# A change to a kernel

A Trainium2 kernel in raw Bass. Each change is traced through the code before it is run; then its result is given, and at the end why.

## The inputs

From the reference program:

~~~python
kernel_name = 'mk_perceiver_d2_seqx_r4_1e10bf'
~~~

The reference program's inputs, by name, type and shape:

~~~text
x: float32 [8, 64, 256]
ctx_1024: float32 [8, 1601, 256]
L0_xattn_Wq: float32 [256, 256]
L0_xattn_Wk: float32 [256, 256]
L0_xattn_Wv: float32 [256, 256]
L0_xattn_Wo: float32 [256, 256]
L0_attn_Wq: float32 [256, 256]
L0_attn_Wk: float32 [256, 256]
L0_attn_Wv: float32 [256, 256]
L0_attn_Wo: float32 [256, 256]
L0_attn_bo: float32 [256]
L0_ffn_Wg: float32 [256, 256]
L0_ffn_bg: float32 [256]
L0_ffn_We: float32 [8, 256, 256]
L0_ffn_be: float32 [8, 256]
L1_xattn_Wq: float32 [256, 256]
L1_xattn_bq: float32 [256]
L1_xattn_Wk: float32 [256, 256]
L1_xattn_bk: float32 [256]
L1_xattn_Wv: float32 [256, 256]
L1_xattn_bv: float32 [256]
L1_xattn_Wo: float32 [256, 256]
L1_xattn_bo: float32 [256]
L1_attn_A: float32 [64, 64]
L1_attn_B: float32 [64, 256]
L1_attn_C: float32 [256, 64]
L1_attn_gamma: float32 [256]
L1_attn_beta: float32 [256]
L1_ffn_router_gate: float32 [8, 256]
L1_ffn_w_gate: float32 [8, 1024, 256]
L1_ffn_router_up: float32 [8, 256]
L1_ffn_w_up: float32 [8, 1024, 256]
L1_ffn_router_down: float32 [8, 1024]
L1_ffn_w_down: float32 [8, 256, 1024]
~~~

## The kernel

This version passes the check below. Parts that the changes do not touch are left out, as marked.

~~~python
from contextlib import ExitStack
import concourse.bass as bass
import numpy as np
from concourse import mybir
F32 = mybir.dt.float32
F16 = mybir.dt.float16
U32 = mybir.dt.uint32
ALU = mybir.AluOpType
ACT = mybir.ActivationFunctionType
AX = mybir.AxisListType
P = 128
D = 256
KC = D // P
B = 8
G = 2 * B
NQ = 64
T = B * NQ
TT = T // P
H = 16
DH = D // H
NP = H // 2
S = 1601
KT = -(-S // P)
HALF = (S + 1) // 2
E = 8
# ... lines 26 to 28 left out
BANK = 512
SIDE = 64
SQUARE = 32
PARTS = 4
VW = DH + 1
GROUPS = H // 4
W_SCALE = 256.0
M_SCALE = 64.0
# ... lines 37 to 43 left out
V_TILES = [range(2 * v, min(2 * v + 2, KT)) for v in range((KT + 1) // 2)]
K_UNITS, V_UNITS = 8, len(V_TILES)
# ... lines 46 to 85 left out
X = [(0, e, 0, 2) for e in range(E)] + [(0, e, 2, 3) for e in range(E)] + [(1, e, 0, 2) for e in range(2)] + \
# ... lines 87 to 111 left out
def events(g, k):
    at = KT * g + k
# ... lines 114 to 122 left out
    for t in range(TT):
        found += [(name, int(name[0] == "q"), t) for name in MID.get(at - KT * (2 * t + 2) - MID_START, [])]
    for t in range(TT - 1):
        ticks = SSM if t < 2 else SSM_THIRD
        found += [(name, 1, t) for name in ticks.get(at - KT * (B + 2 * t + 2) - MID_START, [])]
# ... lines 128 to 133 left out
def scores_first(units):
    at = units.index("S")
    if at and units[at - 1][0] in "KNV":
        return units[:at - 1] + ["S", units[at - 1]] + units[at + 1:]
# ... lines 138 to 140 left out
def has_unit(name, g):
    return name in ("S", "W") or 0 <= round_of(name, g) < G
# ... lines 143 to 146 left out
            "m": 18 + 3 * t}[name[0]]
def place(name, prologue):
    if name[0] in "KNV":
        return int(name[1:]) % 2 if prologue else int(name in SECOND_BANK)
    return 3 if prologue and name[0] == "P" and int(name[1:]) % 2 else 2
# ... lines 152 to 159 stand in the diff
    if name[:2] == "f_" and name[2:].isdigit():
        return "f_r", 8 * t + 2 * int(name[2:]) + 2
    if name[:2] == "s_" and name[2:].isdigit():
        return "scan", 7 * t + int(name[2:]) + 2
    return {"out": ("x_added", TT * layer + t + 1), "a_v": ("a_v", t + 1), "a_qk": ("a_qk", t + 1),
            "a_e": ("a_exp", t + 1), "a_w": ("a_wT", t + 1), "a_z": ("a_z", t + 1), "a_x": ("a_added", t + 1),
            "f_gate": ("f_m", t + 1), "q_make": ("q32_done", TT * layer + t + 1), "s_u": ("scan", 7 * t + 1),
            "s_y": ("gelu", t + 1), "r_logits": ("lgm_in", t + 1), "power": ("am_pow", t + 1)}.get(name)
# ... lines 168 to 174 stand in the diff
        last[at] = read_by(name, r)
    before["q_turn", 0, 0], before["q_make", 0, 0] = None, event_read_by("q_turn", 0, 0)
# ... lines 177 to 183 stand in the diff
                last[at] = read_by(name, r)
            for event in events(g, k):
                if event_read_by(*event):
                    before[event] = last[3]
                    last[3] = event_read_by(*event)
# ... lines 189 to 194 left out
def pairs_and_quarter(i):
    return NP // 2 * (i // NP) + i % 2, i % NP // 2
# ... lines 197 to 202 left out
def build(nc, d, out):
    with ExitStack() as ctx:
        def sb(stack, name, shape, dt=F32):
            return stack.enter_context(nc.sbuf_tensor(name, shape, dt))
        sems = {}
        def sem(name):
            if name not in sems:
                sems[name] = ctx.enter_context(nc.semaphore(name))
            return sems[name]
        def need(eng, name, value):
            if value > 0:
                eng.wait_ge(sem(name), value)
# ... lines 215 to 219 left out
        for i in range(2):
            wkh.append(sb(ctx, f"wkh{i}", [P, KC, D], F16))
            wkl.append(sb(ctx, f"wkl{i}", [P, KC, D], F16))
            wvh.append(sb(ctx, f"wvh{i}", [P, KC, D], F16))
            wvl.append(sb(ctx, f"wvl{i}", [P, KC, D], F16))
# ... lines 225 to 231 stand in the diff
        half = sb(ctx, "half", [P, 1])
        table = sb(ctx, "table", [P, 1])
        bT = sb(ctx, "bT", [P, KC, N])
        cT = sb(ctx, "cT", [N, D])
        rw = sb(ctx, "rw", [P, KC, 2, E])
# ... lines 237 to 245 left out
        SM_IOTA, SM_MIX, SM_HEAD = 2, 10, 18
        with ExitStack() as s:
            am = sb(s, "am", [N, 6, 2, N])
        fb = sb(ctx, "fb", [P, E * D], F16)
        ones16 = sb(ctx, "ones16", [P, P], F16)
        fb32 = sb(ctx, "fb32", [P, E * D // P])
        fbp = sb(ctx, "fbp", [P, 2, E * D // P], F16)
        xn = sb(ctx, "xn", [P, D])
        xnT = sb(ctx, "xnT", [P, KC, P])
        xh = sb(ctx, "xh", [P, KC, P], F16)
        xl = sb(ctx, "xl", [P, KC, P], F16)
# ... lines 257 to 301 left out
        with ExitStack() as s:
            xch.append(sb(s, "xch0", [P, E, KC, T], F16))
            xcl.append(sb(s, "xcl0", [P, E, KC, T], F16))
        aw = sb(ctx, "aw", [P, 4, KC, D])
        wg = sb(ctx, "wg", [P, KC, D])
        fwh = sb(ctx, "fwh", [P, KC, E * D], F16)
        fwl = sb(ctx, "fwl", [P, KC, E * D], F16)
# ... lines 309 to 311 left out
        ks = [sb(ctx, "ks0", [P, NP, S], F16)]
        with ExitStack() as s:
            xch.append(sb(s, "xch1", [P, E, KC, T], F16))
            xcl.append(sb(s, "xcl1", [P, E, KC, T], F16))
            wh = sb(s, "wh", [P, W_RING, KC * E * P], F16)
            wl = sb(s, "wl", [P, W_RING, KC * E * P], F16)
        ks.append(sb(ctx, "ks1", [P, NP, S], F16))
        ch, cl = [sb(ctx, "ch0", [P, KC, S], F16)], [sb(ctx, "cl0", [P, KC, S], F16)]
        kh = sb(ctx, "kh", [P, 2, S], F16)
        kl = sb(ctx, "kl", [P, 2, S], F16)
        k32 = sb(ctx, "k32", [P, 2, QW])
        ch.append(sb(ctx, "ch1", [P, KC, S], F16))
        cl.append(sb(ctx, "cl1", [P, KC, S], F16))
        with ExitStack() as s:
            ih = sb(s, "ih", [P, IT, T], F16)
            il = sb(s, "il", [P, IT, T], F16)
            i32 = sb(s, "i32", [P, 2, T])
            sg = sb(s, "sg", [P, 3, T])
            ldT = sb(s, "ldT", [E, T])
        c32 = [c32a[:, 0, :], c32a[:, 1, :], c32b[:, 0, :], c32b[:, 1, :]]
        v = sb(ctx, "v", [P, KT, H, VW])
        p32 = sb(ctx, "p32", [P, PRING, H * NQ])
        qcur = [sb(ctx, f"qcur{i}", [P, NP, NQ], F16) for i in range(2)]
# ... lines 335 to 341 stand in the diff
        ps = ctx.enter_context(nc.psum_tensor("ps", [P, 8, BANK], F32))
        flat = ps[:, :, :].rearrange("p b c -> p (b c)")
        slot = [flat[:, 2048:2560], flat[:, 2560:3072], flat[:, 3072:4096], flat[:, 1024:2048]]
        mid = ps[:, 3, :]
        pvb = ps[:, 2, 0:GROUPS * NQ].rearrange("p (g q) -> p g q", g=GROUPS)
# ... lines 347 to 350 left out
        def scaled_by_act(i):
            return X_BOTH <= i < len(X) and i % 2 == 1
# ... lines 353 to 363 left out
        def heads_by_dim(q):
            return q.rearrange("p (a c) -> p c a", a=H).unsqueeze(3).broadcast_to([P, DH, H, 4])
        @block.sync
        def _(sp):
            def load(dst, src, name):
                sp.dma_start(dst, src).then_inc(sem(name), 16)
            def load_ctx(n):
# ... lines 371 to 373 left out
                load(c32[ctx_slot(n)][:, 0:w], d["ctxT"][b, :, kc, k0:k0 + w], f"ctx_in{ctx_slot(n)}")
            def load_stage(z):
                if z == STAGE_JOBS - 1:
                    return
                need(sp, "stage_lo", 1 if z == 1 else z - 1 if z > 2 else 0)
# ... lines 379 to 382 left out
                load(stage[stage_at(z)][:, :], src, f"stage_in{stage_at(z)}")
            def store_expert_bias():
                sp.wait_ge(sem("stage_lo"), STAGE_JOBS)
                for n in range(2):
                    load(d["fbparts"][n].rearrange("(p c) -> p c", p=P), fbp[:, n, :], "fb_out")
                sp.wait_ge(sem("fb_out"), 32)
                sp.wait_ge(sem("fb_clear"), 1)
                for n in range(2):
                    load(fb[64 + 32 * n:65 + 32 * n, :], d["fbparts"][n:n + 1, :], "fb_in")
            def restack(r, mt):
                sp.wait_ge(sem("klo_done"), K_UNITS * r + 4 * mt + 4)
                need(sp, "main_mm", 2 * KT * (r - 1) if r > 1 else 0)
                for j in range(4):
                    for n, part in enumerate((kh, kl, kh)):
                        load(ks[r % 2][n + 1:P:PARTS, 4 * mt + j, :], part[32 * j:32 * j + 32, mt, :], f"stacked{mt}")
            def load_queries(r):
                layer, b = r // B, r % B
                sp.wait_ge(sem("q_out"), 48 * (TT * layer + b // 2 + 1))
                need(sp, "main_mm", 2 * KT * (r - 1) if r > 1 else 0)
                if r == 0:
# ... lines 403 to 409 stand in the diff
                need(sp, "p_mm", 2 * NP * (r - 1) if r > 1 else 0)
                load(qbcur[r % 2][:, :, :, :], d["qbscratch"][layer, :, b, :, :, :], f"qbcur_in{r % 2}")
            def store_queries(layer, t):
                sp.wait_ge(sem("ql_done"), TT * layer + t + 1)
                sp.wait_ge(sem("qb_ready"), TT * layer + t + 1)
                for part, q in enumerate((qh, ql)):
                    load(d["qscratch"][layer, part, :, P * t:P * t + P].rearrange("(m p) q -> p m q", m=2), q[:, :, :],
                         "q_out")
                load(d["qbscratch"][layer, :, 2 * t:2 * t + 2, :, :, :],
                     qb[:, :, :, :, :, :].rearrange("p b m w h q -> p b m w (h q)"), "q_out")
            def store_parts(b):
                sp.wait_ge(sem("clo_done"), 4 * b + 4)
                for part, c in enumerate((ch, cl)):
                    load(d["cparts"][b, part], c[b % 2][:, :, :], f"parts_stored{b % 2}")
            def load_parts(r, h):
# ... lines 425 to 427 left out
                sp.wait_ge(sem("v_mm"), V_UNITS * (r - 2) + (4 if h == 0 else V_UNITS))
                need(sp, f"parts_in{h}", 32 * b)
                for part, c in enumerate((ch, cl)):
                    load(c[u][:, :, k0:k0 + w], d["cparts"][b, part, :, :, k0:k0 + w], f"parts_in{h}")
            def event(name, layer, t):
                if name == "q_store":
                    store_queries(layer, t)
                elif name == "a_v":
                    sp.wait_ge(sem("a_v"), t + 1)
                    for n in range(2):
                        load(d["scratch"][2 * t + n].rearrange("h s c -> s h c"),
                             a_v[NQ * n:NQ * n + NQ, :].rearrange("s (h c) -> s h c", h=H), "scratch_out")
# ... lines 440 to 461 left out
            for g in range(G):
                for k in range(KT):
# ... lines 464 to 497 left out
                    if (g, k) == (G - 1, 1):
                        sp.wait_ge(sem("main_mm"), 2 * KT * (G - 1))
# ... lines 500 to 509 left out
        def _(pool):
            def load(dst, src, name):
                pool.dma_start(dst, src).then_inc(sem(name), 16)
            def inverse_root(i):
                pool.wait_ge(sem("var_ready"), i + 1)
                nc.gpsimd.tensor_tensor(rstd[:, :], ve[:, :], half[:, :], ALU.pow).then_inc(sem("rstd_ready"), 1)
# ... lines 516 to 520 left out
            def scale_tokens(i):
                r, e, t0, t1 = X[i]
                if i == 0:
                    pool.wait_ge(sem("k_mm"), K_UNITS * B)
                    pool.wait_ge(sem("v_mm"), V_UNITS * B)
                pool.wait_ge(sem("cmb_done"), t1)
                need(pool, "xcT_mm", i - 1)
                for t in range(t0, t1):
                    ins = nc.gpsimd.tensor_scalar(xg[:, i % 2, t - t0, :], xm[:, t, :], cmb[:, TT * r + t, e:e + 1], None,
                                                  ALU.mult)
                ins.then_inc(sem(f"xg_ready{i % 2}"), 1)
            def event(name, layer, t):
# ... lines 533 to 535 left out
                elif name == "x":
                    if t + 2 < len(X) and t + 2 not in (X_THIRD, X_THIRD + 1) and not scaled_by_act(t + 2):
# ... lines 538 to 544 left out
            nc.gpsimd.memset(half[:, :], -0.5).then_inc(sem("half_ready"), 1)
            nc.gpsimd.memset(qcur[0][:, :, :], 0.0)
            nc.gpsimd.memset(qcur[1][:, :, :], 0.0).then_inc(sem("qcur_zero"), 1)
            load(small[:, :], d["small"], "const_in")
            load(bias[:, :, :], d["bias"], "const_in")
            load(rows[:, :, :], d["rows"][:, 0:4, :], "const_in")
# ... lines 551 to 556 stand in the diff
            load(rdw[:, :, :], d["rdw"], "rw_in")
            pool.wait_ge(sem("half_ready"), 1)
            inverse_root(0)
            nc.gpsimd.memset(v[:, :, :, DH:VW], 1.0).then_inc(sem("v_ones"), 1)
            for ku in range(8):
# ... lines 562 to 564 left out
            for g in range(G):
                for k in range(KT):
                    for name in STEP_UNITS[k]:
                        if name[0] in "KN" and has_unit(name, g):
# ... lines 569 to 581 left out
        def _(pe):
            def mm(o, lhsT, rhs, start, stop, shared=False):
                return nc.tensor.matmul(o, lhsT, rhs, start=start, stop=stop, skip_group_check=shared)
# ... lines 585 to 593 left out
            def k_unit(r, ku, o):
# ... lines 595 to 598 left out
                for kc in range(KC):
                    for n, (a, c) in enumerate(((wkh, ch), (wkh, cl), (wkl, ch))):
                        last = mm(o[:, 0:w], a[layer][:, kc, mt * P:mt * P + P], c[u][:, kc, k0:k0 + w],
                                  kc == 0 and n == 0, kc == KC - 1 and n == 2)
                last.then_inc(sem("k_mm"), 1)
            def v_unit(r, vu, o):
                layer, u = r // B, r % 2
                input_ready(r, int(P * (V_TILES[vu][-1] + 1) > HALF))
                for i, kt in enumerate(V_TILES[vu]):
                    n = TILE_ROWS[kt]
                    for kc in range(KC):
                        for m, (c, w) in enumerate(((ch, wvh), (ch, wvl), (cl, wvh))):
                            last = mm(o[0:n, D * i:D * i + D], c[u][:, kc, P * kt:P * kt + n], w[layer][:, kc, :],
                                      kc == 0 and m == 0, kc == KC - 1 and m == 2)
                last.then_inc(sem("v_mm"), 1)
            def p_unit(r, i, o):
# ... lines 615 to 619 left out
                elif i == 0:
                    pe.wait_ge(sem(f"qbcur_in{r % 2}"), 16 * ((r + 1) // 2))
                pe.wait_ge(sem("khi_done"), K_UNITS * r + 4 * mt + quarter + 1)
                for n in range(2):
                    rr = slice(SIDE * n, SIDE * n + SIDE)
# ... lines 625 to 655 stand in the diff
                need(pe, "exp_done", 2 * KT * g + 2 * k)
                for j in range(NP):
                    for side in range(2):
                        rr = slice(SIDE * side, SIDE * side + SIDE)
                        last = mm(ps[0:n, side, NQ * j:NQ * j + NQ], ks[u][rr, j, P * k:P * k + n], qcur[u][rr, j, :],
                                  True, True)
                        if j == NP - 1:
                            last.then_inc(sem("main_mm"), 1)
            def weigh(g, k):
                n, buf = TILE_ROWS[k], (KT * g + k) % PRING
                if k == 0:
                    need(pe, "oT_done", g)
                if k % 2 == 0:
                    pe.wait_ge(sem("v_done"), V_UNITS * g + k // 2 + 1)
                pe.wait_ge(sem("exp_done"), 2 * KT * g + 2 * k + 2)
                for gr in range(GROUPS):
                    for c in range(4):
                        h = 4 * gr + c
                        at = BANK * (h % 2) + NQ * (h // 2)
                        last = mm(pvb[32 * c:32 * c + VW, gr, :], v[0:n, k, h, :], p32[0:n, buf, at:at + NQ],
                                  k == 0 and gr == 0, k == KT - 1, True)
                last.then_inc(sem("pv_mm"), 1)
            def project(o, lhsT, rhs):
                for kc in range(KC):
                    last = mm(o, lhsT[kc], rhs[kc], kc == 0, kc == KC - 1)
                return last
            def transpose_tokens(i):
                r, e, t0, t1 = X[i]
                if i == 0:
                    pe.wait_ge(sem("max_done"), 2 * NP * G)
                    pe.wait_ge(sem("row_done"), G)
                elif i == X_SECOND:
                    pe.wait_ge(sem("exp_done"), 2 * KT * G)
# ... lines 689 to 695 left out
            def gate_part(n, e, t0, t1):
                if e == 0 and t0 == 0:
                    pe.wait_ge(sem("wlo_done"), n + 1)
                    if n == 0:
                        pe.wait_ge(sem("v_done"), V_UNITS * G)
                if n == 0:
                    pe.wait_ge(sem("xcl_ready"), X.index((0, e, t0, t1)) + 1)
# ... lines 703 to 709 left out
            def event(name, layer, t):
# ... lines 711 to 735 left out
                elif name == "power":
# ... lines 737 to 741 left out
                    mm(mid[0:N, N:2 * N], am[:, t, 0, :], am[:, t, 1, :], True, True).then_inc(sem("am_mm"), 1)
# ... lines 743 to 755 left out
                elif name == "a_w":
# ... lines 757 to 760 left out
                    nc.tensor.transpose(mid[:, D:D + P], a_mT[:, :], ident[:, :]).then_inc(sem("a_w_mm"), 1)
# ... lines 762 to 764 left out
                elif name == "a_x":
                    mm(mid[:, D:2 * D], a_m[:, :], a_z[:, :], True, True).then_inc(sem("a_x_mm"), 1)
# ... lines 767 to 769 left out
                elif name[:2] == "f_":
# ... lines 771 to 777 left out
                    mm(mid[:, :], ones16[64:97, :], fb[64:97, c], True, False)
                    for kc in range(KC):
                        for n, (a, w) in enumerate(((xh, fwh), (xh, fwl), (xl, fwh))):
                            last = mm(mid[:, :], a[:, kc, :], w[:, kc, c], False, kc == KC - 1 and n == 2)
# ... lines 782 to 785 left out
                elif name == "s_y":
                    mm(mid[:, 0:D], st_s[:, :, :].rearrange("n b q -> n (b q)"), cT[:, :], True,
                       True).then_inc(sem("y_mm"), 1)
                elif name[:2] == "s_":
                    i = int(name[2:])
                    mm(mid[0:N, 0:2 * (NQ - (1 << i))], am[:, i, 1, :], st_s[:, :, 0:NQ - (1 << i)], True,
                       True).then_inc(sem("scan_mm"), 1)
                elif name == "r_logits":
                    pe.wait_ge(sem("rw_in"), 32)
                    project(mid[:, 0:2 * E], xT, [rw[:, kc, :, :].rearrange("p r e -> p (r e)") for kc in range(KC)])\
                        .then_inc(sem("r_mm"), 1)
            pe.wait_ge(sem("ident_in"), 16)
            for name in PROLOGUE_UNITS:
# ... lines 799 to 812 stand in the diff
                        elif name == "W" and k > 1:
                            for kt in WEIGH_AT[k]:
                                weigh(g, kt)
                        elif name == "W":
                            for kt in WEIGH_AT[k] if g else ():
# ... lines 818 to 838 left out
            def router_down(it):
                pe.wait_ge(sem("inter"), it + 1)
                last = mm(ps[0:E, 1, :], rdw[:, it, :], i32[:, it % 2, :], it == 0, it == IT - 1)
                last.then_inc(sem("rd_mm"), 1)
            for w in range(GATES, 2 * IT):
# ... lines 844 to 847 left out
                for e in range(E):
                    if w == GATES:
                        pe.wait_ge(sem("xcl_ready"), X.index((1, e, 2, 4)) + 1)
# ... lines 851 to 863 left out
            for e in range(E):
# ... lines 865 to 871 left out
                for t in range(TT):
                    o = down_place(e, t)
                    for it in range(IT):
                        c = slice(D * it, D * it + D)
                        for n, (a, b_) in enumerate(((ih, wh), (ih, wl), (il, wh))):
                            last = mm(o, a[:, it, P * t:P * t + P], b_[:, w % W_RING, c], it == 0 and n == 0,
# ... lines 878 to 883 left out
        def _(act):
            def split_stage(z):
# ... lines 886 to 888 left out
                if z < 2:
                    w = s[:, :].rearrange("p (k w c) -> p k w c", k=KC, w=2)
                    nc.scalar.activation(wkh[z][:, :, :], w[:, :, 0, :], ACT.Copy, scale=W_SCALE)
                    ins = nc.scalar.activation(wvh[z][:, :, :], w[:, :, 1, :], ACT.Copy, scale=W_SCALE)
                elif z < 6:
                    ins = nc.scalar.activation(fwh[:, (z - 2) // 2, 1024 * (z % 2):1024 * (z % 2) + 1024], s[:, :],
                                               ACT.Copy, scale=W_SCALE)
                else:
                    ins = nc.scalar.activation(fbp[:, 0, :], fb32[:, :], ACT.Copy, scale=W_SCALE)
                ins.then_inc(sem("stage_hi"), 1)
            def split_ctx(n):
                g, i, s = n // 4, n % 4, ctx_slot(n)
                h, kc, u = i // 2, i % 2, g % 2
                k0, w = HALVES[h]
                act.wait_ge(sem(f"ctx_in{s}"), 16 * ctx_loads(n))
                need(act, "v_mm", V_UNITS * (g - 2) + (4 if h == 0 else V_UNITS))
                need(act, f"parts_stored{u}", 32 * (g // 2))
# ... lines 906 to 912 stand in the diff
                    need(act, "klo_done", K_UNITS * r + i - 1)
                    need(act, f"stacked{mt}", 16 * 12 * r)
                    how = dict(scale=1 / W_SCALE)
                    func = ACT.Copy
# ... lines 917 to 920 left out
                elif letter == "V" and layer == 0:
                    kts = V_TILES[i]
                    n = TILE_ROWS[kts[0]]
                    act.wait_ge(sem("v_mm"), V_UNITS * r + i + 1)
                    need(act, "pv_mm", KT * (r - 1) + kts[-1] + 1)
# ... lines 926 to 940 stand in the diff
                for side in range(2):
                    act.wait_ge(sem("main_mm"), 2 * step + side + 1)
                    nc.scalar.activation(p32[0:n, step % PRING, BANK * side:BANK * side + BANK], ps[0:n, side, :],
                                         ACT.Exp, scale=DH ** -0.5).then_inc(sem("exp_done"), 1)
            def split_w(w):
                act.wait_ge(sem(f"w_in{w % 3}"), 16 * (w // 3 + 1))
                if w == 0:
                    for mt in range(2):
                        act.wait_ge(sem(f"stacked{mt}"), 16 * 12 * G)
                    act.wait_ge(sem("p_mm"), 2 * NP * G)
                    act.wait_ge(sem("klo_done"), K_UNITS * G)
                    act.wait_ge(sem("v_mm"), V_UNITS * G)
                elif w >= W_RING:
                    unit = w - W_RING
                    act.wait_ge(sem("gu_mm"), min(unit + 1, 2 * IT))
                    need(act, "d_mm", unit + 1 - 2 * IT)
                nc.scalar.activation(wh[:, w % W_RING, :], w32[:, w % 3, :], ACT.Copy, scale=W_SCALE)\
                   .then_inc(sem("whi_done"), 1)
            def split_tokens(i):
                r, e, t0, t1 = X[i]
# ... lines 961 to 964 left out
                if r == 1:
                    act.wait_ge(sem("main_mm"), 2 * KT * G)
                o = ps[:, token_bank(i), :].rearrange("p (k c) -> p k c", k=KC)[:, :, 0:P * (t1 - t0)]
                nc.scalar.activation(xch[r][:, e, :, P * t0:P * t1], o, ACT.Copy).then_inc(sem("xch_ready"), 1)
                if scaled_by_act(i + 2):
                    r, e, t0, t1 = X[i + 2]
                    act.wait_ge(sem("cmb_done"), t1)
                    for t in range(t0, t1):
                        ins = nc.scalar.activation(xg[:, i % 2, t - t0, :], xm[:, t, :], ACT.Copy,
                                                   scale=cmb[:, TT * r + t, e:e + 1])
                    ins.then_inc(sem(f"xg_ready{i % 2}"), 1)
            def event(name, layer, t):
                if name.endswith("_turn"):
# ... lines 978 to 981 left out
                    if name == "f_turn":
                        act.wait_ge(sem("xnT_ready"), m + 1)
                        nc.scalar.activation(xh[:, :, :], xnT[:, :, :], ACT.Copy).then_inc(sem("xh_ready"), 1)
                elif name == "q_make":
# ... lines 986 to 988 left out
                    for mt in range(2):
                        o = mid[:, P * mt:P * mt + P]
                        if layer:
                            ins = nc.scalar.activation(q32[:, mt, :], o, ACT.Identity, bias=bias[:, 0, mt:mt + 1])
                        else:
                            ins = nc.scalar.activation(q32[:, mt, :], o, ACT.Copy)
                    ins.then_inc(sem("q32_done"), 1)
                    act.wait_ge(sem("q32_done"), q + 1)
                    need(act, "q_out", 48 * q)
                    nc.scalar.activation(qh[:, :, :], q32[:, :, :], ACT.Copy).then_inc(sem("qh_done"), 1)
                elif name == "q_mask" and layer:
                    for n in range(4):
                        ins = nc.scalar.activation(qb[:, :, :, n // 2, n % 2, :],
                                                   qh[:, :, :].rearrange("p m (b q) -> p b m q", b=2), ACT.Copy,
                                                   scale=small[:, SM_HEAD + n:SM_HEAD + n + 1])
                    ins.then_inc(sem("qb_ready"), 1)
                elif name == "stage":
                    split_stage(t)
                elif name == "power":
                    act.wait_ge(sem("am_mm"), t + 1)
                    nc.scalar.activation(am[:, t + 1, :, :], mid[0:N, 0:2 * N].rearrange("p (w c) -> p w c", w=2),
                                         ACT.Copy).then_inc(sem("am_pow"), 1)
                elif name == "a_qk":
# ... lines 1012 to 1015 left out
                    nc.scalar.activation(a_k[:, :], mid[:, D:2 * D], ACT.Copy).then_inc(sem("a_qk"), 1)
# ... lines 1017 to 1020 left out
                elif name == "a_w":
                    act.wait_ge(sem("a_w_mm"), t + 1)
                    nc.scalar.activation(a_wT[:, :, :], mid[:, 0:D].rearrange("p (k c) -> p k c", k=KC), ACT.Copy)
                    nc.scalar.activation(a_m[:, :], mid[:, D:D + P], ACT.Copy).then_inc(sem("a_wT"), 1)
# ... lines 1025 to 1028 left out
                elif name[:2] == "f_" and name[2:].isdigit():
# ... lines 1030 to 1032 left out
                    for n in range(2):
                        q = 8 * t + 2 * i + n
                        need(act, "f_add", q - 3)
                        nc.scalar.activation(f_y[:, q % 4, :], mid[:, D * n:D * n + D], ACT.Relu,
                                             scale=f_w[:, 2 * i + n:2 * i + n + 1]).then_inc(sem("f_r"), 1)
# ... lines 1038 to 1055 left out
            act.dma_start(ident[:, :], d["ident"]).then_inc(sem("ident_in"), 16)
# ... lines 1057 to 1086 left out
            def inner(it):
                act.wait_ge(sem("gu_mm"), UNITS.index((0, it)) + 1)
                if it == 0:
                    act.wait_ge(sem("pv_mm"), KT * G)
# ... lines 1091 to 1094 left out
                nc.scalar.activation(ih[:, it, :], i32[:, it % 2, :], ACT.Copy).then_inc(sem("ihi_done"), 1)
# ... lines 1096 to 1104 left out
            nc.scalar.activation(ldT[:, :], ps[0:E, 1, :], ACT.Copy).then_inc(sem("ldT_ready"), 1)
# ... lines 1106 to 1111 left out
        def _(dve):
            chained = [0]
            def link(ins):
                chained[0] += 1
                ins.then_inc(sem("dve_chain"), 1)
                dve.wait_ge(sem("dve_chain"), chained[0])
            def stats(src):
                link(nc.vector.bn_stats(st[:, :], src))
                link(nc.vector.bn_aggr(mv[:, :], st[:, :]))
                nc.vector.tensor_scalar(ve[:, :], mv[:, 1:2], LN_EPS, None, ALU.add).then_inc(sem("var_ready"), 1)
            def norm(i, dst, src):
                dve.wait_ge(sem("rstd_ready"), i + 1)
                return nc.vector.tensor_scalar(dst, src, mv[:, 0:1], rstd[:, 0:1], ALU.subtract, ALU.mult)
            def split_stage(z):
                dve.wait_ge(sem("stage_hi"), z + 1)
                s = stage[stage_at(z)]
                if z < 2:
                    w = s[:, :].rearrange("p (k w c) -> p k w c", k=KC, w=2)
                    for n, (hi, lo) in enumerate(((wkh, wkl), (wvh, wvl))):
                        ins = nc.vector.scalar_tensor_tensor(lo[z][:, :, :], w[:, :, n, :], W_SCALE, hi[z][:, :, :],
                                                             ALU.mult, ALU.subtract)
                else:
# ... lines 1134 to 1138 left out
                    ins = nc.vector.scalar_tensor_tensor(lo, s, W_SCALE, hi, ALU.mult, ALU.subtract)
                ins.then_inc(sem("stage_lo"), 1)
            def split_ctx(n):
                g, i, s = n // 4, n % 4, ctx_slot(n)
                h, kc, u = i // 2, i % 2, g % 2
                k0, w = HALVES[h]
                dve.wait_ge(sem("chi_done"), n + 1)
                nc.vector.tensor_tensor(cl[u][:, kc, k0:k0 + w], c32[s][:, 0:w], ch[u][:, kc, k0:k0 + w],
# ... lines 1147 to 1153 stand in the diff
                    dve.wait_ge(sem("v_mm"), V_UNITS * r + i + 1)
                    need(dve, "pv_mm", KT * (r - 1) + kts[-1] + 1)
                    nc.vector.scalar_tensor_tensor(
                        v[0:n, kts[0]:kts[-1] + 1, :, 0:DH],
                        o[0:n, 0:D * len(kts)].rearrange("p (k h d) -> p k h d", h=H, d=DH), 1 / W_SCALE,
                        rows[0:n, 3, :].rearrange("p (h d) -> p h d", h=H).unsqueeze(1)
                        .broadcast_to([n, len(kts), H, DH]), ALU.mult, ALU.add).then_inc(sem("v_done"), 1)
                elif letter == "P":
# ... lines 1162 to 1180 stand in the diff
                link(nc.vector.transpose(sumsT[:, :], ps[:, 2, 0:GROUPS * NQ]))
                link(nc.vector.reciprocal(inverse[:, :], sumsT[:, DH:GROUPS * NQ:SQUARE]))
                link(nc.vector.transpose(rinv[:, :], inverse[:, :].unsqueeze(2)
                                         .broadcast_to([P, GROUPS * NQ // SQUARE, SQUARE])))
                nc.vector.tensor_tensor(oT[:, :, NQ * (r % 2):NQ * (r % 2) + NQ], pvb,
                                        rinv[:, :].rearrange("p (g q) -> p g q", g=GROUPS), ALU.mult)\
                  .then_inc(sem("oT_done"), 1)
            def split_w(w):
                dve.wait_ge(sem("whi_done"), w + 1)
                nc.vector.scalar_tensor_tensor(wl[:, w % W_RING, :], w32[:, w % 3, :], W_SCALE, wh[:, w % W_RING, :],
                                               ALU.mult, ALU.subtract).then_inc(sem("wlo_done"), 1)
            def split_tokens(i):
                r, e, t0, t1 = X[i]
# ... lines 1194 to 1197 left out
            def leading_two(which, n):
                ins = None
                for i in range(3 * TT)[which]:
                    ins = nc.vector.max(top[:, i, :], lgm[:, i, :])
                link(ins)
                for i in range(3 * TT)[which]:
                    ins = nc.vector.max_index(topi[:, i, :], top[:, i, :], lgm[:, i, :])
                link(ins)
# ... lines 1206 to 1208 left out
            def combine(which, n):
                dve.wait_ge(sem("r_exp"), n + 1)
                link(nc.vector.tensor_scalar(prt[:, which, 0:1], pr[:, which, 1:2], 1.0, None, ALU.add))
                link(nc.vector.reciprocal(pr[:, which, 0:1], prt[:, which, 0:1]))
                link(nc.vector.tensor_tensor(prt[:, which, 1:2], pr[:, which, 1:2], pr[:, which, 0:1], ALU.mult))
                for i in range(3 * TT)[which]:
                    nc.vector.tensor_scalar(cmb[:, i, :], small[:, SM_IOTA:SM_IOTA + E], topf[:, i, 0:1],
                                            pr[:, i, 0:1], ALU.is_equal, ALU.mult)
                    ins = nc.vector.tensor_scalar(cmb2[:, i, :], small[:, SM_IOTA:SM_IOTA + E], topf[:, i, 1:2],
# ... lines 1218 to 1226 left out
            def event(name, layer, t):
                xt = x[:, t % TT, :]
                if name == "out":
                    dve.wait_ge(sem("xo_mm"), TT * layer + t + 1)
                    ins = nc.vector.tensor_tensor(xt, xt, mid[:, 0:D], ALU.add)
                    ins.then_inc(sem("x_added"), 1)
# ... lines 1233 to 1255 left out
                elif name == "a_p":
# ... lines 1257 to 1259 left out
                    for n in range(2):
                        ins = nc.vector.tensor_tensor(
# ... lines 1262 to 1264 left out
                    ins.then_inc(sem("a_mT"), 1)
# ... lines 1266 to 1278 left out
                elif name == "f_gate":
# ... lines 1280 to 1282 left out
                    nc.vector.tensor_scalar(f_s[:, 0:1], f_s[:, 2:3], -1.0, None, ALU.mult).then_inc(sem("f_m"), 1)
                elif name == "f_pick":
# ... lines 1285 to 1292 left out
                    nc.vector.tensor_scalar(f_w[:, :], small[:, SM_IOTA:SM_IOTA + E], f_f[:, 0:1], f_s[:, 2:3],
                                            ALU.is_equal, ALU.mult).then_inc(sem("f_w"), 1)
# ... lines 1295 to 1306 left out
                elif name in ("q_mask", "q_store") and not layer:
                    for n in range(2) if name == "q_mask" else range(2, 4):
                        ins = nc.vector.tensor_scalar(qb[:, :, :, n // 2, n % 2, :],
                                                      qh[:, :, :].rearrange("p m (b q) -> p b m q", b=2),
                                                      small[:, SM_HEAD + n:SM_HEAD + n + 1], None, ALU.mult)
                    if name == "q_store":
                        ins.then_inc(sem("qb_ready"), 1)
                elif name in ("s_0", "s_1", "s_2", "s_3", "s_4", "s_5"):
# ... lines 1315 to 1317 left out
                    nc.vector.tensor_tensor(st_s[:, :, back:NQ], st_s[:, :, back:NQ],
                                            mid[0:N, 0:2 * (NQ - back)].rearrange("n (b q) -> n b q", b=2),
# ... lines 1320 to 1323 left out
                elif name == "g_norm":
                    link(norm(stats_index(name, layer, t), g_n[:, :], g_a[:, :]))
                    if t == 0:
                        dve.wait_ge(sem("gamma_in"), 16)
                    link(nc.vector.tensor_tensor(g_a[:, :], g_n[:, :], rows[:, 0, :], ALU.mult))
                    link(nc.vector.tensor_tensor(g_n[:, :], g_a[:, :], rows[:, 1, :], ALU.add))
                elif name == "g_parts":
                    link(nc.vector.tensor_scalar(g_f[:, :], g_n[:, :], 0.0, 0.0, ALU.mult, ALU.is_equal))
                    nc.vector.tensor_scalar(g_m[:, :], g_n[:, :], F32_MAX, None, ALU.is_gt)
                    link(nc.vector.tensor_tensor(g_z[:, :], xt, g_n[:, :], ALU.add))
                elif name == "g_clean":
                    nc.vector.copy_predicated(xt, g_f[:, :], g_z[:, :])
                    link(nc.vector.scalar_tensor_tensor(g_a[:, :], g_n[:, :], -F32_MAX, g_m[:, :], ALU.is_lt,
                                                        ALU.subtract))
                    link(nc.vector.scalar_tensor_tensor(xt, g_a[:, :], -CLAMP, xt, ALU.mult, ALU.add))
# ... lines 1339 to 1343 left out
                      .then_inc(sem("lgm_in"), 1)
                    dve.wait_ge(sem("lgm_in"), t + 1)
                    leading_two(slice(t, 2 * TT, TT), t)
                elif name == "r_pick":
                    combine(slice(t, 2 * TT, TT), t)
# ... lines 1349 to 1354 stand in the diff
            split_stage(0)
            split_ctx(0)
            split_ctx(1)
            dve.wait_ge(sem("const_in"), 64)
# ... lines 1359 to 1364 left out
            split_ctx(2)
            split_ctx(3)
            for name in PROLOGUE_UNITS:
                if name != "Q":
# ... lines 1369 to 1377 stand in the diff
            dve.wait_ge(sem("max_done"), 2 * NP)
            nc.vector.memset(pvb, 0.0).then_inc(sem("pv_clear"), 1)
            for g in range(G):
                for k in range(KT):
                    for name in STEP_UNITS[k]:
                        if name not in ("S", "W") and has_unit(name, g):
# ... lines 1384 to 1398 left out
            for it in range(IT):
# ... lines 1400 to 1403 left out
                link(nc.vector.tensor_scalar(sg[:, 1, :], sg[:, 0, :], 1.0, None, ALU.add))
                link(nc.vector.reciprocal(sg[:, 2, :], sg[:, 1, :]))
                link(nc.vector.tensor_tensor(sg[:, 1, :], sg[:, 2, :], g_ps, ALU.mult))
# ... lines 1407 to 1410 left out
                nc.vector.scalar_tensor_tensor(i32[:, it % 2, :], u_ps, 1 / (W_SCALE * W_SCALE), sg[:, 1, :],
                                               ALU.mult, ALU.mult).then_inc(sem("inter"), 1)
# ... lines 1413 to 1424 left out
            for e in range(E):
# ... lines 1426 to 1430 left out
                for t in range(TT):
# ... lines 1432 to 1434 left out
                    ins = nc.vector.scalar_tensor_tensor(x[:, t, :], o, cmb2[:, 2 * TT + t, e:e + 1], x[:, t, :],
                                                         ALU.mult, ALU.add)
                    if e == E - 1:
                        ins.then_inc(sem("x_final"), 1)
                if e < E - 1:
                    ins.then_inc(sem("y_added"), 1)
def lay_out(a):
# ... lines 1442 to 1445 left out
    d["ctxT"] = a["ctx_1024"].transpose(0, 2, 1).reshape(B, KC, P, S).transpose(0, 2, 1, 3)
    d["wkv"] = np.stack([np.stack([chunks(a[f"L{i}_xattn_Wk"].T), chunks(a[f"L{i}_xattn_Wv"].T)], 2) for i in range(2)])
    d["wq"] = np.stack([chunks(a[f"L{i}_xattn_Wq"].T) for i in range(2)])
    wo = np.zeros((2, 4, 2 * DH, GROUPS, D), np.float32)
    for i in range(2):
        wo[i, :, 0:DH] = a[f"L{i}_xattn_Wo"].T.reshape(GROUPS, 4, DH, D).transpose(1, 2, 0, 3)
    d["wo"] = wo.reshape(2, P, GROUPS, D)
    d["aw"] = np.stack([chunks(a[f"L0_attn_W{n}"]) for n in "qkvo"], 1)
    d["bias"] = np.stack([a["L1_xattn_bq"].reshape(2, P).T, a["L1_xattn_bk"].reshape(2, P).T], 1)
    rows = np.stack([a["L0_attn_bo"], a["L0_ffn_bg"], a["L1_xattn_bo"], a["L1_xattn_bv"], a["L1_attn_gamma"],
                     a["L1_attn_beta"]])
    d["rows"] = np.broadcast_to(rows, (P, 6, D))
# ... lines 1458 to 1460 left out
    d["am"] = np.stack([a["L1_attn_A"], a["L1_attn_A"].T], 1)
    d["bT"] = chunks(a["L1_attn_B"].T)
    d["cT"] = a["L1_attn_C"].T
    d["rw"] = np.stack([chunks(a["L1_ffn_router_gate"].T), chunks(a["L1_ffn_router_up"].T)], 2)
    d["rdw"] = chunks(a["L1_ffn_router_down"].T)
    gu = np.stack([a["L1_ffn_w_gate"], a["L1_ffn_w_up"]])
    d["wgu"] = gu.reshape(2, E, IT, P, KC, P).transpose(2, 0, 5, 4, 1, 3).reshape(2 * IT, P, KC * E * P)
    d["wd"] = a["L1_ffn_w_down"].reshape(E, D, IT, P).transpose(0, 3, 2, 1).reshape(E, P, IT * D)
    d["ident"] = np.eye(P, dtype=np.float32)
    small = np.zeros((P, 24), np.float32)
    small[:, 2:2 + E] = np.arange(E)
    for n in range(2):
        for q in range(4):
            small[:, 10 + 4 * n + q] = (np.arange(P) // NQ == n) & (np.arange(P) % 4 == q)
# ... lines 1475 to 1482 stand in the diff
    from concourse.bass_utils import run_bass_kernel_spmd
    arrays = lay_out({k: np.asarray(w) for k, w in inputs.items()})
    nc = bacc.Bacc("TRN2", target_bir_lowering=False, num_devices=1)
    d = {k: nc.dram_tensor(f"in_{k}", w.shape, mybir.dt.from_np(w.dtype), kind="ExternalInput").ap()
         for k, w in arrays.items()}
    d["scratch"] = nc.dram_tensor("scratch", (B, H, NQ, DH), F32, kind="Internal").ap()
    d["fbparts"] = nc.dram_tensor("fbparts", (2, E * D), mybir.dt.float16, kind="Internal").ap()
    d["cparts"] = nc.dram_tensor("cparts", (B, 2, P, KC, S), mybir.dt.float16, kind="Internal").ap()
    d["qscratch"] = nc.dram_tensor("qscratch", (2, 2, D, T), mybir.dt.float16, kind="Internal").ap()
    d["qbscratch"] = nc.dram_tensor("qbscratch", (2, P, B, 2, 2, 2 * NQ), mybir.dt.float16, kind="Internal").ap()
    out = nc.dram_tensor("out", (T, D), F32, kind="ExternalOutput").ap()
    build(nc, d, out.rearrange("(t p) c -> p t c", p=P))
    r = run_bass_kernel_spmd(nc, [{f"in_{k}": w for k, w in arrays.items()}], core_ids=[0])
    return r.results[0]["out"].reshape(B, NQ, D)
~~~

## The check

Each version is built for the chip and then run in the instruction-level simulator with its race detector on. The run must end, and the outputs must be finite and agree with the reference within bounds. A version can fail by a data race, a semaphore race, a deadlock, NaN or inf, wrong values, a read of memory that it has not written, or a refusal by the build. The simulator fills memory that was never written with NaN and refuses most reads of bytes that still belong to an earlier tile.

## Change 1, to the kernel above

~~~diff
--- before.py
+++ after.py
@@ -152,8 +152,7 @@
 def read_by(name, r):
     i = int(name[1:] or 0)
     return {"K": ("khi_done", K_UNITS * r + i + 1), "N": ("khi_done", K_UNITS * r + i + 1),
-            "V": ("v_done", V_UNITS * r + i + 1), "P": ("max_done", 2 * NP * r + i + 1),
-            "T": ("row_done", r + 1)}[name[0]]
+            "V": ("v_done", V_UNITS * r + i + 1), "P": ("max_done", 2 * NP * r + i + 1)}[name[0]]
 def event_read_by(name, layer, t):
     if name.endswith("_turn"):
         return "xnT_ready", turn_index(name, layer, t) + 1
@@ -168,7 +167,7 @@
 def users_before():
     before, last = {}, {3: ("q32_done", 1)}
     for name in PROLOGUE_UNITS:
-        if name == "Q":
+        if name in ("Q", "T"):
             continue
         r, at = (1 if name[0] == "N" else 0), place(name, True)
         before[name, r] = last.get(at)
@@ -177,7 +176,7 @@
     for g in range(G):
         for k in range(KT):
             for name in STEP_UNITS[k]:
-                if name in ("S", "W") or not has_unit(name, g):
+                if name in ("S", "W", "T") or not has_unit(name, g):
                     continue
                 r, at = round_of(name, g), place(name, False)
                 before[name, r] = last.get(at)
@@ -225,7 +224,6 @@
         wq = sb(ctx, "wq", [P, KC, D])
         wo = sb(ctx, "wo", [P, GROUPS, D])
         ident = sb(ctx, "ident", [P, P])
-        ident16 = sb(ctx, "ident16", [P, P], F16)
         small = sb(ctx, "small", [P, 24])
         bias = sb(ctx, "bias", [P, 2, 2])
         rows = sb(ctx, "rows", [P, 4, D])
@@ -335,7 +333,9 @@
         qbcur = [sb(ctx, f"qbcur{i}", [P, 2, 2, P], F16) for i in range(2)]
         mpart = sb(ctx, "mpart", [P, NP, 4])
         m32 = sb(ctx, "m32", [P, NP])
-        m16 = sb(ctx, "m16", [P, NP], F16)
+        m16 = sb(ctx, "m16", [P, SQUARE], F16)
+        mT = sb(ctx, "mT", [P, SQUARE], F16)
+        at = sb(ctx, "at", [P, NP, NQ], mybir.dt.uint16)
         rinv = sb(ctx, "rinv", [P, GROUPS * NQ])
         sumsT = sb(ctx, "sumsT", [P, GROUPS * NQ])
         inverse = sb(ctx, "inverse", [P, GROUPS * NQ // SQUARE])
@@ -403,7 +403,7 @@
                     sp.wait_ge(sem("qcur_zero"), 1)
                 for n, part in enumerate((0, 0, 1)):
                     heads = d["qscratch"][layer, part, :, NQ * b:NQ * b + NQ]
-                    load(qcur[r % 2][n + 1:P:PARTS, :, :], heads.rearrange("(j i) q -> i j q", j=NP), "qcur_in")
+                    load(qcur[r % 2][n + 1:P:PARTS, :, :], heads.rearrange("(j i) q -> i j q", j=NP), f"qcur_in{r % 2}")
             def load_high_queries(r):
                 layer, b = r // B, r % B
                 sp.wait_ge(sem("q_out"), 48 * (TT * layer + b // 2 + 1))
@@ -551,6 +551,7 @@
             load(fb32[:, :], d["fb"], "const_in")
             load(wo[:, :, :], d["wo"][0], "wo0_in")
             load(am[:, 0, :, :], d["am"], "am_in")
+            load(at[:, :, :], d["at"], "at_in")
             load(bT[:, :, :], d["bT"], "ssm_in")
             load(cT[:, :], d["cT"], "ssm_in")
             load(rw[:, :, :, :], d["rw"], "rw_in")
@@ -625,31 +626,22 @@
                     last = mm(o[:, BANK * n:BANK * n + w], qbcur[r % 2][rr, mt, j0 % 2, :], kh[rr, mt, k0:k0 + w], True,
                               True)
                 last.then_inc(sem("p_mm"), 1)
-            def t_unit(r, o):
-                if r == 0:
-                    pe.wait_ge(sem("const_ready"), 1)
-                pe.wait_ge(sem("m_ready"), r + 1)
-                for j in range(NP):
-                    last = mm(o[0:1, P * j:P * j + P], m16[:, j:j + 1], ident16[:, :], True, True)
-                last.then_inc(sem("t_mm"), 1)
             def run_unit(name, r, prologue=False):
                 room(name, r)
                 letter, i = name[0], int(name[1:] or 0)
-                o = slot[place(name, prologue)]
+                o = None if letter == "T" else slot[place(name, prologue)]
                 if letter in "KN":
                     k_unit(r, i, o)
                 elif letter == "V":
                     v_unit(r, i, o)
                 elif letter == "P":
                     p_unit(r, i, o)
-                elif letter == "T":
-                    t_unit(r, o)
             def scores(g, k):
                 n, u = TILE_ROWS[k], g % 2
                 if k == 0:
                     if g < 2:
                         pe.wait_ge(sem(f"ones_in{g}"), 16)
-                    pe.wait_ge(sem("qcur_in"), 16 * 3 * (g + 1))
+                    pe.wait_ge(sem(f"qcur_in{g % 2}"), 16 * 3 * (g // 2 + 1))
                     pe.wait_ge(sem("row_done"), g + 1)
                     for mt in range(2):
                         pe.wait_ge(sem(f"stacked{mt}"), 16 * 12 * (g + 1))
@@ -799,14 +791,14 @@
                 if name == "Q":
                     event("q_turn", 0, 0)
                     event("q_make", 0, 0)
-                else:
+                elif name != "T":
                     run_unit(name, int(name[0] == "N"), True)
             pe.wait_ge(sem("const_in"), 64)
             pe.wait_ge(sem("pv_clear"), 1)
             for g in range(G):
                 for k in range(KT):
                     for name in STEP_UNITS[k]:
-                        if not has_unit(name, g):
+                        if name == "T" or not has_unit(name, g):
                             continue
                         if name == "S":
                             scores(g, k)
@@ -906,7 +898,7 @@
                 nc.scalar.activation(ch[u][:, kc, k0:k0 + w], c32[s][:, 0:w], ACT.Copy).then_inc(sem("chi_done"), 1)
             def after_unit(name, r, prologue=False):
                 letter, i, layer = name[0], int(name[1:] or 0), r // B
-                o = slot[place(name, prologue)]
+                o = None if letter == "T" else slot[place(name, prologue)]
                 if letter in "KN":
                     mt, (k0, w) = i // 4, QUARTERS[i % 4]
                     act.wait_ge(sem("k_mm"), K_UNITS * r + i + 1)
@@ -926,15 +918,6 @@
                     nc.scalar.activation(v[0:n, kts[0]:kts[-1] + 1, :, 0:DH],
                                          o[0:n, 0:D * len(kts)].rearrange("p (k h d) -> p k h d", h=H, d=DH),
                                          ACT.Copy, scale=1 / W_SCALE).then_inc(sem("v_done"), 1)
-                elif letter == "T":
-                    act.wait_ge(sem("t_mm"), r + 1)
-                    need(act, "main_mm", 2 * KT * (r - 1))
-                    act.wait_ge(sem("qcur_in"), 16 * 3 * (r + 1))
-                    for side in range(2):
-                        ins = nc.scalar.activation(qcur[r % 2][SIDE * side:SIDE * side + 1, :, :],
-                                                   o[0:1, :].rearrange("p (j s q) -> p s j q", j=NP, s=2)[:, side],
-                                                   ACT.Copy, scale=-1.0)
-                    ins.then_inc(sem("row_done"), 1)
             def exps(g, k):
                 n, step = TILE_ROWS[k], KT * g + k
                 need(act, "pv_mm", step - PRING + 1)
@@ -1147,7 +1130,7 @@
                                         ALU.subtract).then_inc(sem("clo_done"), 1)
             def after_unit(name, r, prologue=False):
                 letter, i, layer = name[0], int(name[1:] or 0), r // B
-                o = slot[place(name, prologue)]
+                o = None if letter == "T" else slot[place(name, prologue)]
                 if letter == "V" and layer == 1:
                     kts = V_TILES[i]
                     n = TILE_ROWS[kts[0]]
@@ -1162,19 +1145,22 @@
                     j0, quarter = pairs_and_quarter(i)
                     w = QUARTERS[quarter][1]
                     dve.wait_ge(sem("p_mm"), 2 * NP * r + i + 1)
-                    if i == 0:
-                        need(dve, "m32_done", r)
                     nc.vector.reduce_max(mpart[:, j0:j0 + 3:2, quarter],
                                          o.rearrange("p (b c) -> p b c", b=2)[:, :, 0:w],
                                          AX.X).then_inc(sem("max_done"), 1)
                 elif letter == "T":
                     dve.wait_ge(sem("max_done"), 2 * NP * (r + 1))
-                    need(dve, "m_ready", r)
-                    nc.vector.reduce_max(m32[:, :], mpart[:, :, :], AX.X).then_inc(sem("m32_done"), 1)
-                    dve.wait_ge(sem("m32_done"), r + 1)
-                    need(dve, "t_mm", r)
-                    nc.vector.tensor_scalar(m16[:, :], m32[:, :], 1 / M_SCALE, None, ALU.mult)\
-                      .then_inc(sem("m_ready"), 1)
+                    link(nc.vector.reduce_max(m32[:, :], mpart[:, :, :], AX.X))
+                    link(nc.vector.tensor_scalar(m16[:, 0:SQUARE:PARTS], m32[:, :], -1 / M_SCALE, None, ALU.mult))
+                    link(nc.vector.transpose(mT[:, :], m16[:, :]))
+                    if r == 0:
+                        dve.wait_ge(sem("at_in"), 16)
+                    need(dve, "main_mm", 2 * KT * (r - 1))
+                    dve.wait_ge(sem(f"qcur_in{r % 2}"), 16 * 3 * (r // 2 + 1))
+                    nc.vector.copy_predicated(qcur[r % 2][:, :, :].rearrange("p j (b q) -> p (j b) q", b=2),
+                                              at[:, :, :].rearrange("p j (b q) -> p (j b) q", b=2),
+                                              mT[:, :].unsqueeze(1).broadcast_to([P, 2 * NP, SQUARE]))\
+                      .then_inc(sem("row_done"), 1)
             def divide(r):
                 dve.wait_ge(sem("pv_mm"), KT * (r + 1))
                 need(dve, "xo_mm", r // 2)
@@ -1349,6 +1335,7 @@
                     nc.vector.nop().then_inc(sem("cmb_done"), 1)
                 elif name == "x":
                     split_tokens(t)
+            nc.vector.memset(m16[:, :], 0.0)
             dve.wait_ge(sem("x_in"), 16)
             event("q_stats", 0, 0)
             event("q_norm", 0, 0)
@@ -1369,9 +1356,6 @@
                     after_unit(name, int(name[0] == "N"), True)
                 if name in FIRST_CTX_LOW:
                     split_ctx(FIRST_CTX_LOW[name])
-                if name == "P11":
-                    dve.wait_ge(sem("ident_in"), 16)
-                    nc.vector.tensor_copy(ident16[:, :], ident[:, :]).then_inc(sem("const_ready"), 1)
             nc.vector.memset(fb[64:97, :], 0.0).then_inc(sem("fb_clear"), 1)
             nc.vector.memset(ones16[64:97, :], 1.0).then_inc(sem("ones16"), 1)
             dve.wait_ge(sem("v_ones"), 1)
@@ -1475,8 +1459,11 @@
     small[:, 18:22] = np.arange(P)[:, None] // DH % 4 == np.arange(4)
     d["small"] = small
     ones = np.zeros((2, DH, NP, S), np.float16)
-    ones[:, 0] = M_SCALE
+    ones[:, :] = M_SCALE
     d["ones"] = ones.reshape(2 * DH, NP, S)
+    p, j, half = np.ogrid[0:P, 0:NP, 0:2]
+    place_of_max = (p % PARTS == 0) & (p % SQUARE // PARTS == j) & (p // SQUARE % 2 == half)
+    d["at"] = np.repeat(place_of_max, SQUARE, axis=2).astype(np.uint16)
     return {k: np.ascontiguousarray(w) for k, w in d.items()}
 def kernel(**inputs):
     import concourse.bacc as bacc
~~~

### Trace

1. The hunks, in order.
 - `read_by`: the T entry goes.
 - `users_before`: T is skipped in both loops, so slot 2 (banks 6-7) loses its row_done user.
 - Allocation: ident16 goes.
 - m16 grows to [P,32] F16; mT [P,32] F16 and at [P,8,64] uint16 are new.
 - `load_queries`: qcur_in is split by round parity.
 - Pool: at is loaded on at_in.
 - PE: t_unit, const_ready, m_ready and t_mm go. T is skipped, and scores wait for qcur_in{g%2}.
 - ACT: the row copy into qcur goes.
 - DVE: T is now max, scale, transpose and predicated copy; P0 drops m32_done. There is an early memset of m16, and the ident16 copy goes.
 - `lay_out`: all 32 ones rows become M_SCALE, and a mask "at" is added.

2. Does the slot chain still hold in slot 2? Old T wrote `o[0:1, ...]` there and its reader was row_done. New T touches no PSUM: `o = None if letter == "T"`, and neither the DVE nor the ACT T path uses o. The next unit in slot 2 must therefore wait only for the previous real user, which `last[at] = read_by(name, r)` records. For a unit, `room` is reached only from run_unit, and both PE loops skip T (`elif name != "T"`, `if name == "T" or not has_unit`), so neither the missing dictionary key nor the missing read_by entry is asked for.

3. Where do the maxima land? `m16[:, 0:SQUARE:PARTS]` is columns 0,4,...,28, eight columns for m32 [P,8]. Per the Trainium skill's VectorE page, the vector transpose works in independent 32x32 blocks. So mT[32b+4j, i] = m16[32b+i, 4j] = -max(32b+i, j)/64.
 Partition 32b+i is side b//2, query 32*(b%2)+i. For partition 76: b=2, j=3, so it holds side 1, pair 3, queries 0-31.
 The mask is true where p%4==0, p%32//4==j and p//32%2==half. For 76: 0, 12//4=3, 2%2=0, so pair 3, half 0. That agrees. For 124: b=3, j=7, half 1, side 1. That agrees too. For 0: side 0, pair 0, half 0.

4. Does the matmul sum exactly one of them? `scores` contracts rows 64*side to 64*side+63. For pair j and query half h, row 64*side+32h+4j is nonzero; the other rows at 0 mod 4 hold the Pool memset's 0.0, since queries load only into `n+1:P:PARTS` (rows 1, 2, 3 mod 4). The product is -max/64 times the ones row. Row 76 previously met a zero in ks; `ones[:, :] = M_SCALE` makes all 32 rows 64. The load of ones itself is left out, but d["ones"] keeps its shape (32, 8, 1601), matching 0:P:4. Over later rounds the same positions are overwritten, so nothing stale adds in. The sign moved from `scale=-1.0` to -1/64, and the F16 rounding is symmetric. The values stand.

5. Shapes and dtypes of the new operands. The mask is ogrid [128,8,2] repeated 32 times on axis 2, giving [128,8,64] uint16, which is at's shape. In the copy, qcur and at become [128,16,32] (j step 64, b step 32, mergeable), and mT broadcasts over the middle axis to [128,16,32]. All lie in SBUF from partition 0, so the different-quadrant hazard does not arise. Data and destination are both F16. copy_predicated already appears in g_clean; whether a uint16 mask with F16 data is accepted, the Trainium skill does not say. The mask is integral and of the data's width, which leaves a small build risk.

6. Is every byte read by the transpose written? Columns not at a multiple of 4 come from `nc.vector.memset(m16[:, :], 0.0)`, with no increment of its own. The skill's PSUM page gives VectorE's queue as strict FIFO, while its VectorE page warns that adjacency alone does not make a read safe. Between the memset and the transpose lie many link waits on later instructions, beginning with q_stats, and a link on the scaled write directly before the transpose. The bytes are written and visible.

7. DVE-internal order. reduce_max to m32, the scaling and the transpose are each linked, so each result is complete before the next reads it. P0 of the next round rewrites mpart; the removed m32_done wait protected that, and now link(reduce_max) has completed before DVE issues anything later. For mT, the next transpose (round r+1) comes after copy r and many chained waits. m16 likewise.

8. qcur ordering across engines. copy_predicated addresses all partitions of qcur[r%2], so it must be ordered against DMA, Pool and PE.
 - r=0: DVE waits at_in 16 and qcur_in0 ≥ 48; those loads followed SP's qcur_zero wait.
 - r=1: qcur_in1 ≥ 48, SP having passed qcur_zero earlier; `need(main_mm, 0)` is void, and qcur[1] has no earlier reader.
 - r=2: main_mm ≥ 26, all of round 0's scores; qcur_in0 ≥ 96.
 - r=15: main_mm ≥ 364, rounds 0-13; qcur_in1 ≥ 384, eight rounds of 48.
 Scores wait `16 * 3 * (g // 2 + 1)` on the same parity and row_done ≥ g+1. The load for r+2 waits main_mm 26*(r+1), past scores r, which waited for row_done. So the copy is ordered before it.

9. Can a qcur_in wait be met by the wrong increments? Three loads of 16 make 48 per round. The next round on the same parity is not issued until round r's scores are over, and those follow both waits. Only the full count is waited for, as the DMA page demands. No mixing.

10. Can DVE now block where ACT used to? T(r) follows max_done for all P of r; for r ≥ 1, P needs qbcur, which needs q_out of the same pair, so load_queries' q_out condition is already met. Its main_mm condition is round r-2, the one DVE waits for too. PE's scores of r-2 stand ahead of round r-1 and need exps and row_done of earlier rounds. What remains is whether SP reaches load_queries(r) without first waiting for something DVE does after T(r); that SP order and STEP_UNITS are left out. restack waits klo_done and main_mm; no printed line has DVE produce klo_done. No cycle appears in the printed lines, but this stays the open risk.

11. Removed waits and names. const_ready guarded only ident16, whose reader is gone. m_ready, t_mm and m32_done have no remaining printed user. transpose_tokens(0) still waits row_done ≥ G, and DVE increments it once per round, 16 in all. The closure name `at` is local to weigh and to module functions, so `at[:, :, :]` in pool and after_unit resolves to the tensor, as far as printed lines show.

12. Space: -256 +48 +64 +1024 = +880 bytes per partition. The total cannot be formed from the printed lines.

13. Weighing: layout, scale and counts agree for first, middle and last rounds. The riskiest access is copy_predicated over all of qcur; it is closed by `dve.wait_ge(sem(f"qcur_in{r % 2}"), ...)` with the main_mm wait before it and row_done after it. Residual doubt lies in the unseen SP order, the uint16 mask and space. A pass is expected.

Verdict before the run: it passes the check (chance of passing: 79 in 100).

### Result

The version passed the check. It also gave the right result on a Trainium2 chip.

## Why change 1 passed

A near version failed with a semaphore race:

~~~text
SemaphoreRace: DVE (I-17880) waits for semaphore $113 qcur_in >= 48, which can be met by SP (I-76) (incremented it to 16), SP (I-77) (incremented it to 32), SP (I-78) (incremented it to 48) and also by SP (I-78) (incremented it to 48), SP (I-99) (incremented it to 64), SP (I-100) (incremented it to 80): on hardware the wait may pass after either.
~~~

From that version to this one:

~~~diff
--- before.py
+++ after.py
@@ -404,5 +404,5 @@
                 for n, part in enumerate((0, 0, 1)):
                     heads = d["qscratch"][layer, part, :, NQ * b:NQ * b + NQ]
-                    load(qcur[r % 2][n + 1:P:PARTS, :, :], heads.rearrange("(j i) q -> i j q", j=NP), "qcur_in")
+                    load(qcur[r % 2][n + 1:P:PARTS, :, :], heads.rearrange("(j i) q -> i j q", j=NP), f"qcur_in{r % 2}")
             def load_high_queries(r):
                 layer, b = r // B, r % B
@@ -642,5 +642,5 @@
                     if g < 2:
                         pe.wait_ge(sem(f"ones_in{g}"), 16)
-                    pe.wait_ge(sem("qcur_in"), 16 * 3 * (g + 1))
+                    pe.wait_ge(sem(f"qcur_in{g % 2}"), 16 * 3 * (g // 2 + 1))
                     pe.wait_ge(sem("row_done"), g + 1)
                     for mt in range(2):
@@ -1157,5 +1157,5 @@
                         dve.wait_ge(sem("at_in"), 16)
                     need(dve, "main_mm", 2 * KT * (r - 1))
-                    dve.wait_ge(sem("qcur_in"), 16 * 3 * (r + 1))
+                    dve.wait_ge(sem(f"qcur_in{r % 2}"), 16 * 3 * (r // 2 + 1))
                     nc.vector.copy_predicated(qcur[r % 2][:, :, :].rearrange("p j (b q) -> p (j b) q", b=2),
                                               at[:, :, :].rearrange("p j (b q) -> p (j b) q", b=2),
~~~

The weakest place is DVE's new wait on the query loads. `load_queries(0)` and `load_queries(1)` share the q_out threshold, 48, and `need(sp, "main_mm", ...)` is void for both, so both rounds' loads can be in flight together.

With one `qcur_in`, the near version's DVE wait for 48 could be met by I-76 to I-78, or by I-78 with I-99 and I-100. The copy could then run before round 0's rows had landed. The message reports this; the DMA page states the rule: give each in-flight slot its own semaphore.

Here `f"qcur_in{r % 2}"` makes the pair distinct. Same-parity reuse is ordered too. `load_queries(r + 2)` waits main_mm 26(r+1), that is, all scores of round r, and those followed `row_done` r+1, which the copy increments after its own wait. Each round adds 48, matching `16 * 3 * (r // 2 + 1)`.

The original kernel also used one `qcur_in`, waited on by ACT and PE. Why that was unambiguous there is not settled by the printed lines; the SP order is left out. The placement of the maxima also agrees, and the chip gave the right result.

The trace in hindsight. Step 9 decided it, with the order from step 8: same-parity loads follow the scores that follow both waits. It does not say that rounds 0 and 1 would have mixed on one name, which is what the split prevents.

Step 2's "reached only from run_unit", step 4's ones load, step 6's `q_stats` and step 10's SP order rest on left-out lines. The result settles the uint16 mask, the space and the absence of a deadlock in this build.

To carry over. When a DMA completion wait moves to another engine, check whether the next slot's loads can be issued before that wait is met; if so, one semaphore per in-flight buffer, with the buffer's reuse ordered behind the wait, keeps the count unambiguous.
